# A change to a kernel

A Trainium2 kernel in raw Bass. Each change is traced through the code before it is run; then its result is given, and at the end why.

## The inputs

The reference program's inputs, by name, type and shape:

~~~text
x: float32 [16, 256, 256]
ctx_1024: float32 [16, 77, 256]
L0_attn_w_qkv: float32 [768, 256]
L0_attn_w_out: float32 [256, 256]
L0_attn_b_out: float32 [256]
L0_xattn_Wq: float32 [256, 256]
L0_xattn_bq: float32 [256]
L0_xattn_Wk: float32 [256, 256]
L0_xattn_bk: float32 [256]
L0_xattn_Wv: float32 [256, 256]
L0_xattn_bv: float32 [256]
L0_ffn_ln1_weight: float32 [256]
L0_ffn_ln1_bias: float32 [256]
L0_ffn_ln2_weight: float32 [256]
L0_ffn_ln2_bias: float32 [256]
L0_ffn_qkv_weight: float32 [384, 256]
L0_ffn_proj_weight: float32 [256, 256]
L0_ffn_router_weight: float32 [8, 256]
L0_ffn_moe_w1: float32 [8, 256, 512]
L0_ffn_moe_w2: float32 [8, 512, 256]
~~~

## The kernel

This version passes the check below. Parts that the changes do not touch are left out, as marked.

~~~python
from contextlib import ExitStack
import numpy as np
import concourse.bass as bass
from concourse import mybir
F32 = mybir.dt.float32
F32R = mybir.dt.float32r
BF16 = mybir.dt.bfloat16
I32 = mybir.dt.int32
U32 = mybir.dt.uint32
ALU = mybir.AluOpType
ACT = mybir.ActivationFunctionType
AX = mybir.AxisListType.X
P = 128
B, N, D = 16, 256, 256
TOKENS = B * N
C = D // P
T = N // P
HD = 16
CTX = 77
H, KV = 16, 4
REP = H // KV
NI = 4
SENDS = 3
GROUPS = TOKENS // P // NI
TILES = TOKENS // P
E, F = 8, 512
# ... lines 27 to 29 left out
MOE_TILES = 2 * TOKENS // P + E - 1
EPS = 1e-5
LOW = -1e38
BIG = 3.4028234663852886e38
class Steps:
    def __init__(self, eng, sem):
        self.eng, self.sem, self.base, self.n = eng, sem, 0, 0
    def mark(self, ins):
        ins.then_inc(self.sem, 1)
        self.n += 1
        return self.base + self.n
    def need(self, value):
        self.eng.wait_ge(self.sem, value)
    def need_apart(self, value):
        wait_apart(self.eng, self.sem, value)
    def chain(self, ins):
        self.need(self.mark(ins))
# ... lines 47 to 53 left out
def wait(eng, sem, value):
    if not isinstance(value, int) or value > 0:
        eng.wait_ge(sem, value)
def wait_apart(eng, sem, value):
    eng.wait_ge(sem, value)
    eng.nop(nofuse=True)
def bcast(ap, shape):
    return ap.to_broadcast(shape)
class Batch:
    def __init__(self, turn, par):
        self.turn, self.par, self.n = turn, par, turn * 2 + par
    def off(self, d):
        return Batch(self.turn + (self.par + d) // 2, (self.par + d) % 2)
    @property
    def there(self):
        return not isinstance(self.n, int) or 0 <= self.n < B
def upto(n):
    return min(n, B) if isinstance(n, int) else n
class Memory:
    def __init__(self, nc, stack, prefix):
        self.nc, self.stack, self.prefix = nc, stack, prefix
    def sb(self, name, shape, dt=F32):
        return self.stack.enter_context(self.nc.sbuf_tensor(f"{self.prefix}_{name}", shape, dt))
    def ps(self, name, shape):
        return self.stack.enter_context(self.nc.psum_tensor(f"{self.prefix}_{name}", shape, F32))
    def sem(self, name):
        return self.stack.enter_context(self.nc.semaphore(f"{self.prefix}_{name}"))
# ... lines 81 to 84 left out
        ins = nc.tensor.matmul(out, a_lo, b_hi, start=False, stop=(stop and i == len(pairs) - 1))
    return ins
def layer_norm_stats(steps, nc, rows, stats, mv, to_pool):
    k = rows.shape[1]
    for t in range(k):
        last = steps.mark(nc.vector.bn_stats(stats[:, t, :], rows[:, t, :]))
    steps.need_apart(last)
    for t in range(k):
        ins = nc.vector.bn_aggr(mv[:, t, :], stats[:, t, :])
        if t < k - 1:
            steps.mark(ins)
    ins.then_inc(to_pool, 1)
# ... lines 97 to 202 left out
def two_attentions(nc, mem_all, dram, const, kept, keep):
    with ExitStack() as stack:
# ... lines 205 to 208 left out
        resid, x2_out = keep["resid"], keep["x2_out"]
# ... lines 210 to 227 left out
        xv = m.sb("xv", [CTX, D])
        sc = m.sb("sc", [P, T, CTX])
        top = m.sb("top", [P, T])
        prob = m.sb("prob", [P, T, CTX])
# ... lines 232 to 243 stand in the diff
        p_kv = [m.ps(f"p_kv{t}", [P, 2 * D]) for t in range(T)]
        p_num = [m.ps("p_num_v", [P, 2 * D]), m.ps("p_num_p", [P, 2 * D])]
        p_v, p_p = p_num
        p_out = p_att = m.ps("p_out_att", [P, 2, D])
        p_o = m.ps("p_o", [P, T, D])
        x_t_in = kept["x_t_in"]
        x_tok_in, ctx_in = ([m.sem(f"{n}{i}") for i in range(2)] for n in ("x_tok_in", "ctx_in"))
        s_ready, var_ready, var_done, rstd_ready = (
            [m.sem(f"{n}{i}") for i in range(2)] for n in ("s_ready", "var_ready", "var_done", "rstd_ready"))
# ... lines 253 to 262 stand in the diff
            for j in repeat(B // 2 - 3):
                step(Batch(j + 2, 0))
                step(Batch(j + 2, 1))
            for b in range(B - 2, B + 3):
                step(Batch(b // 2, b % 2))
# ... lines 268 to 272 left out
        with nc.Block() as block:
            @block.sync
            def _(sp):
                def load_x_t(k):
                    wait(sp, x_split, k.n - 1)
                    sp.dma_start(x_t[k.par][:, :, :], dram["x_t"][:, :, bass.ds(k.n * N, N)]).then_inc(x_t_in[k.par], 16)
                def load_later_weights():
                    for name in ("ln1_w", "ln1_b", "ln2_w", "ln2_b"):
                        sp.dma_start(keep[name][:, :], dram[name]).then_inc(keep["weights_in"], 16)
                    for name in ("w_qkv2", "w_router"):
                        sp.dma_start(keep[name][:, :, :], dram[name]).then_inc(keep["weights_in"], 16)
                    for half in range(2):
                        sp.dma_start(keep["w_proj"][half * P // 2:(half + 1) * P // 2, :, :], dram["w_proj"])\
                          .then_inc(keep["weights_in"], 16)
                def load_experts(k):
                    sp.dma_start(keep["w1"][:, k.n:k.n + 1, :], dram["moe_w1_rows"][:, k.n:k.n + 1, :])\
                      .then_inc(keep["experts_in"], 16)
                    sp.dma_start(keep["w2"][:, 2 * k.n:2 * k.n + 2, :], dram["moe_w2_rows"][:, 2 * k.n:2 * k.n + 2, :])\
                      .then_inc(keep["experts_in"], 16)
                def load(k):
                    if k.off(2).there:
                        load_x_t(k.off(2))
                    wait(sp, s_ready[0], k.n - 1)
                    sp.dma_start(x_tok[k.par][:, :, :], dram["x_rows"][:, bass.ds(k.n * T, T), :])\
                      .then_inc(x_tok_in[k.par], 16)
                    wait(sp, v_mm, k.n - 1)
                    sp.dma_start(ctx_b[k.par][:, :, :], dram["ctx_t"][:, :, bass.ds(k.n * CTX, CTX)])\
                      .then_inc(ctx_in[k.par], 16)
# ... lines 301 to 317 stand in the diff
                    ins = nc.gpsimd.memset(v[i][:, :, :, P:P + 1], 1.0)
                ins.then_inc(ones_set, 1)
                pool.wait_ge(weights_in, 48)
                def root(which, turns):
                    wait_apart(pool, var_ready[which], turns)
                    nc.gpsimd.tensor_scalar(var[which][:, :], mv[which][:, :, 1], EPS, None, ALU.add).then_inc(var_done[which], 1)
                    pool.wait_ge(var_done[which], turns)
                    nc.gpsimd.tensor_tensor(rstd[which][:, :], var[which][:, :], const["minus_half"][:, 0:T], ALU.pow)\
                      .then_inc(rstd_ready[which], 1)
# ... lines 327 to 330 left out
                def step(k):
                    ahead, nxt, pre, old = k.off(2), k.off(1), k.off(-1), k.off(-2)
                    if pre.there:
                        root(0, pre.n + 1)
                        pool.wait_ge(x1_ready, pre.n + 1)
                        wait(pool, s_ready[1], pre.n - 1)
                        nc.gpsimd.tensor_tensor(x1_bv[pre.par][:, :, :], x1[pre.par][:, :, :],
                                                bcast(b_v[:, :].unsqueeze(1), [P, T, D]), ALU.add).then_inc(x1_bv_ready, 1)
                    if nxt.there:
                        pool.wait_ge(x_tok_in[nxt.par], nxt.turn * 16 + 16)
                        nc.gpsimd.tensor_tensor(x_tok[nxt.par][:, :, :], x_tok[nxt.par][:, :, :],
                                                bcast(b_out[:, :].unsqueeze(1), [P, T, D]), ALU.add).then_inc(bias_added, 1)
                    if ahead.there:
                        x_low(ahead)
                    if old.there:
# ... lines 346 to 353 stand in the diff
            def _(act):
                def q_features(k):
                    act.wait_ge(q_mm, k.n + 1)
# ... lines 357 to 359 left out
                def kv_features(k, t):
                    act.wait_ge(kv_mm, k.n * T + t + 1)
                    if t == 0:
                        wait(act, k_ready, k.n)
# ... lines 364 to 376 left out
                def x1_t_copy(k):
                    act.wait_ge(x1_t_mm, k.n + 1)
                    wait(act, s_mm, k.n)
                    nc.scalar.activation(x1_t[:, :, :], p_x1[:, :, :], ACT.Copy).then_inc(x1_t_ready, 1)
                def exponentials(k):
                    act.wait_ge(sc_ready, k.n + 1)
                    wait(act, p_t_mm, k.n)
                    for t in range(T):
                        nc.scalar.activation(prob[:, t, :], sc[:, t, :], ACT.Exp, bias=top[:, t:t + 1],
                                             accum_out=total[k.par][:, t:t + 1]).then_inc(exp_done, 1)
                def prob_t_copy(k):
                    act.wait_ge(p_t_mm, k.n + 1)
                    wait(act, o_mm, k.n)
                    nc.scalar.activation(prob_t[:, :, :], p_p[0:CTX, 0:T * P].rearrange("p (t n) -> p t n", t=T),
                                         ACT.Copy).then_inc(prob_t_ready, 1)
                def xv_copy(k):
                    act.wait_ge(v_mm, k.n + 1)
                    nc.scalar.activation(xv[:, :], p_v[0:CTX, 0:D], ACT.Copy).then_inc(xv_ready, 1)
                def normalise_and_store(k):
# ... lines 396 to 402 stand in the diff
                    ahead, nxt, pre, old, older = k.off(2), k.off(1), k.off(-1), k.off(-2), k.off(-3)
                    if old.there:
                        prob_t_copy(old)
                        xv_copy(old)
# ... lines 407 to 425 left out
            def _(dve):
                steps = Steps(dve, dve_step)
                def q_combine(k):
                    dve.wait_ge(q_exp, k.n + 1)
                    wait(dve, num_mm, k.n - 1)
                    nc.vector.scalar_tensor_tensor(q[k.par][:, :, :].rearrange("p c n -> p (c n)"), e_q[:, :], 1.0, r_q[:, :],
                                                   ALU.min, ALU.add).then_inc(q_ready, 1)
                def k_combine(n):
                    dve.wait_ge(kv_act, n.n * T + T)
                    wait(dve, sum_mm, n.n - 1)
                    nc.vector.scalar_tensor_tensor(k[n.par][:, :, :], e_k[:, :, :], 1.0, r_k[:, :, :],
                                                   ALU.min, ALU.add).then_inc(k_ready, 1)
# ... lines 438 to 449 left out
                def divide(n):
                    dve.wait_ge(num_mm, n.n + 1)
                    products = [p_num[t][:, 0:C * (P + P // HD)].rearrange("p (c e) -> p c e", c=C) for t in range(T)]
                    for t in range(T):
                        last = steps.mark(nc.vector.tensor_scalar(den[:, t, :].rearrange("p (c h) -> p c h", c=C),
# ... lines 455 to 511 left out
                def step(n):
                    nxt, pre, old = n.off(1), n.off(-1), n.off(-2)
# ... lines 514 to 535 left out
            def _(pe):
# ... lines 537 to 546 left out
                def project_kv(n, t):
                    wait(pe, kv_act, (n.n - 1) * T + t + 1)
                    rows = slice(t * P, (t + 1) * P)
# ... lines 550 to 581 left out
                def project_out(n):
                    pe.wait_ge(att_split, n.n + 1)
                    for t in range(T):
                        rows = slice(t * P, (t + 1) * P)
# ... lines 586 to 628 left out
                def step(n):
                    nxt, pre, old = n.off(1), n.off(-1), n.off(-2)
# ... lines 631 to 657 left out
class Banks:
    def __init__(self, m, name, banks, order):
        self.banks = [m.ps(f"{name}{i}", [P, 512]) for i in range(banks)]
        self.full = [m.sem(f"{name}_full{i}") for i in range(banks)]
        self.free = [m.sem(f"{name}_free{i}") for i in range(banks)]
# ... lines 663 to 668 left out
        bank, turn = self.turn(*what)
# ... lines 670 to 672 left out
        bank, turn = self.turn(*what)
# ... lines 674 to 679 left out
        bank, turn = self.turn(*what)
        eng.wait_ge(self.free[bank], turn + 1)
def send_rows(nc, dram, keep, g, tiles):
    for u in tiles:
        for k in range(2):
            nc.gpsimd.indirect_dma_start(
                out=dram["dispatched"], out_offset=bass.IndirectOffsetOnAxis(ap=keep["slot_u"][g % SENDS][:, u, k:k + 1], axis=0),
                in_=keep["xh2"][g % SENDS][:, u, :], in_offset=None).then_inc(keep["scattered"][g % SENDS], 16)
def batch_axis_attention(nc, mem_all, dram, const, keep):
    BLK = P // B
    HALF = P // 2
    with ExitStack() as stack:
        m = Memory(nc, stack, "ba")
# ... lines 693 to 703 stand in the diff
        k_diag = [m.sb(f"k_diag{i}", [P, 2, BLK, KV, B]) for i in range(2)]
        v_turned = m.sb("v_turned", [P, BLK, 2, KV, B])
        v_diag = [m.sb(f"v_diag{i}", [P, BLK, P]) for i in range(2)]
        prob = [m.sb(f"prob{i}", [P, 32, B]) for i in range(2)]
# ... lines 708 to 710 left out
        h_rows = m.sb("h_rows", [P, NI, D])
# ... lines 712 to 720 left out
        masked = m.sb("masked", [P, NI, 2, E])
        hot = m.sb("hot", [P, NI, 2, E])
        slot = m.sb("slot", [P, NI, 2])
        tokens = m.sb("tokens", [P, TILES])
# ... lines 725 to 731 stand in the diff
        for n in range(-2, GROUPS + 1):
            for what, g, parts in (("s", n, 2), ("kv", n + 1, 1), ("q", n + 1, 2), ("p", n, 2), ("x", n + 2, 2), ("o", n, 2),
                                   ("v", n + 1, 2), ("a", n, 2), ("h", n - 1, 2)):
# ... lines 735 to 741 stand in the diff
        with nc.Block() as block:
            @block.gpsimd
            def _(pool):
                done = s["pool_const"]
                nc.gpsimd.iota(experts[:, :], [[1, E]], base=0, channel_multiplier=0,
                               allow_small_or_imprecise_dtypes=True).then_inc(done, 1)
                nc.gpsimd.iota(segments[:, :], [[SEGMENT, E]], base=0, channel_multiplier=0,
                               allow_small_or_imprecise_dtypes=True).then_inc(done, 1)
                nc.gpsimd.memset(picked[:, NI, :], 0.0).then_inc(done, 1)
                nc.gpsimd.memset(count[:, :], 0.0).then_inc(done, 1)
                nc.gpsimd.memset(one_e[:, :], 1.0).then_inc(done, 1)
                nc.gpsimd.memset(tail[:, :, :], 0.0).then_inc(done, 1)
                nc.gpsimd.iota(tail_no[:, :], [[P, 2]], base=2 * TOKENS, channel_multiplier=1,
                               allow_small_or_imprecise_dtypes=True).then_inc(done, 1)
                nc.gpsimd.iota(tile_no[:, :], [[1, MOE_TILES]], base=0, channel_multiplier=0,
                               allow_small_or_imprecise_dtypes=True).then_inc(done, 1)
                nc.gpsimd.iota(tokens[:, :], [[1, TILES]], base=0, channel_multiplier=TILES,
                               allow_small_or_imprecise_dtypes=True).then_inc(done, 1)
                pool.wait_ge(done, 9)
# ... lines 761 to 788 stand in the diff
                pool.wait_ge(s["keep_done"], GROUPS * 2)
# ... lines 790 to 812 stand in the diff
                        nc.scalar.activation(out[:, c], bank[:, :], ACT.Identity, bias=bias[:, c:c + 1], scale=scale[:, c:c + 1])\
                          .then_inc(free, 1)
                def x_turned(g):
# ... lines 816 to 832 left out
                def exponential(g, i):
                    act.wait_ge(s["shift_done"], 2 * g + i + 1)
                    nc.scalar.activation(prob[i][:, :, :], prob[i][:, :, :], ACT.Exp).then_inc(s["exp_done"], 1)
# ... lines 836 to 882 left out
                        gates(n - 2)
                    if there(n - 1):
                        second_rows(n - 1)
# ... lines 886 to 907 stand in the diff
                    if g >= 2:
                        for i in range(2):
                            bank_of.wait_full(dve, "s", g - 2, i)
                    for ip in range(2):
                        src = bank[:, ip * P:(ip + 1) * P].rearrange("p (b t) -> p b t", b=BLK).unsqueeze(2)
                        ins = nc.vector.tensor_tensor(k_diag[g % 2][:, ip, :, :, :], bcast(src, [P, BLK, KV, B]),
                                                      bcast(own_kv[:, :].unsqueeze(1).unsqueeze(3), [P, BLK, KV, B]), ALU.mult)
                        if ip == 0:
                            steps.mark(ins)
                    ins.then_inc(s["k_ready"], 1)
                def values(g):
# ... lines 919 to 930 left out
                    dve.sem_inc(s["v_turned"], 1)
                def score_top(g, i):
# ... lines 933 to 937 left out
                    shifted_scores = steps.mark(nc.vector.tensor_tensor(
                        prob[i][:, :, :], scores, bcast(top[i][:, :].unsqueeze(2), [P, 32, B]), ALU.subtract))
                    steps.need(shifted_scores)
                    dve.sem_inc(free, 1)
                    dve.sem_inc(s["shift_done"], 1)
                def normalise_prob(g, i):
                    dve.wait_ge(s["exp_done"], 2 * g + i + 1)
                    steps.chain(nc.vector.tensor_reduce(total[i][:, :], prob[i][:, :, :], AX, ALU.add))
                    steps.chain(nc.vector.reciprocal(rec[i][:, :], total[i][:, :]))
                    nc.vector.tensor_tensor(prob[i][:, :, :], prob[i][:, :, :],
                                            bcast(rec[i][:, :].unsqueeze(2), [P, 32, B]), ALU.mult).then_inc(s["prob_ready"], 1)
                added = {}
                def add(g, i):
                    bank, free = bank_of.read(dve, "a", g, i)
# ... lines 952 to 958 stand in the diff
                    dve.sem_inc(s["h_ready"], 1)
                def route_pick(g):
                    if g == 0:
                        dve.wait_ge(s["pool_const"], 11)
                    dve.wait_ge(s["logits_mm"], g + 1)
                    steps.need_apart(steps.mark(nc.vector.tensor_copy(logits[:, :, :],
                                                                      p_r[:, 0:NI * E].rearrange("p (u e) -> p u e", e=E))))
                    for u in range(NI):
                        last = steps.mark(nc.vector.max(best[:, u, :], logits[:, u, :]))
                    steps.need_apart(last)
                    leader = best[:, :, 0:1]
                    wait(dve, s["slots_ready"], g)
                    steps.mark(nc.vector.tensor_tensor(shifted[:, :, 0:E], logits[:, :, :], bcast(leader, [P, NI, E]),
# ... lines 972 to 975 left out
                    for u in range(NI):
                        last = steps.mark(nc.vector.max_index(best_at[:, u, :], best[:, u, :], logits[:, u, :]))
                    steps.need(last)
                    rows = xh2[g % SENDS]
# ... lines 980 to 982 left out
                    for k in range(2):
                        last = steps.mark(nc.vector.tensor_tensor(hot[:, :, k, :], bcast(chosen[:, :, k:k + 1], [P, NI, E]),
# ... lines 985 to 988 left out
                def route_slots(g):
                    dve.wait_ge(s["gates_exp"], g + 1)
                    steps.chain(nc.vector.tensor_reduce(gate_sum[:, :], shifted[:, :, 0:E], AX, ALU.add))
                    steps.chain(nc.vector.reciprocal(gate_rec[:, :], gate_sum[:, :]))
                    steps.mark(nc.vector.tensor_tensor(xh2[g % SENDS][:, :, D + 3:D + 5], shifted[:, :, E:E + 2],
                                                       bcast(gate_rec[:, :].unsqueeze(2), [P, NI, 2]), ALU.mult))
                    dve.wait_ge(s["place_mm"], g + 1)
                    places = p_r[:, NI * E:(2 * NI + 1) * E].rearrange("p (u e) -> p u e", e=E)
                    steps.chain(nc.vector.tensor_tensor(place[:, :, :], places[:, 0:NI, :],
                                                        bcast(count[:, :].unsqueeze(1), [P, NI, E]), ALU.add))
                    steps.mark(nc.vector.tensor_tensor(count[:, :], places[:, NI, :], count[:, :], ALU.add))
                    steps.chain(nc.vector.tensor_tensor(place[:, :, :], place[:, :, :],
                                                        bcast(segments[:, :].unsqueeze(1), [P, NI, E]), ALU.add))
                    steps.chain(nc.vector.tensor_tensor(masked[:, :, :, :], bcast(place[:, :, :].unsqueeze(2), [P, NI, 2, E]),
                                                        hot[:, :, :, :], ALU.mult))
# ... lines 1004 to 1011 stand in the diff
                        normalise_prob(n, 0)
                        normalise_prob(n, 1)
                    if there(n + 1):
                        keys(n + 1)
                        values(n + 1)
                    if there(n - 1) and n < GROUPS:
# ... lines 1018 to 1025 stand in the diff
                        if n == GROUPS - 1:
                            second_statistics(n)
                    if there(n - 2):
                        route_slots(n - 2)
                dve.wait_ge(s["keep_done"], GROUPS * 2)
            @block.tensor
            def _(pe):
                ident = const["identity"]
                pe.wait_ge(keep["weights_in"], 128)
                def turn_rows(g, what, ready, rows):
                    pe.wait_ge(ready, g + 1)
# ... lines 1037 to 1058 left out
                def scores(g):
                    pe.wait_ge(s["k_ready"], g + 1)
# ... lines 1061 to 1078 left out
                def turn_prob(g, i):
                    pe.wait_ge(s["prob_ready"], 2 * g + i + 1)
# ... lines 1081 to 1085 left out
                def turn_values(g):
                    pe.wait_ge(s["v_turned"], g + 1)
# ... lines 1088 to 1158 left out
def experts(nc, mem_all, dram, const, keep):
    with ExitStack() as stack:
        m = Memory(nc, stack, "ex")
        count, experts, segments, one_e, tile_no = (keep[n] for n in ("count", "experts", "segments", "one_e", "tile_no"))
        n_tiles, up_to, before = m.sb("n_tiles", [P, E]), m.sb("up_to", [P, E]), m.sb("before", [P, E])
# ... lines 1164 to 1167 left out
        wide, hot_t = m.sb("wide", [P, MOE_TILES, E]), m.sb("hot_t", [P, MOE_TILES, E])
# ... lines 1169 to 1191 left out
        s = {n: m.sem(n) for n in names}
        xm_in = [m.sem(f"xm_in{i}") for i in range(2)]
        ym_out = [m.sem(f"ym_out{i}") for i in range(2)]
# ... lines 1195 to 1199 left out
        TURNS = [(0, 2), (2, 2)] + [(first, WIDEST) for first in range(4, TILES - 4, WIDEST)] + [(TILES - 4, 2), (TILES - 2, 2)]
# ... lines 1201 to 1205 left out
        var_ready, var_done, rstd_ready, shift_ready, out_ready = (
            m.sem(n) for n in ("var_ready", "var_done", "rstd_ready", "shift_ready", "out_ready"))
        y_in = [m.sem(f"y_in{i}") for i in range(DEPTH)]
        out_stored = [m.sem(f"out_stored{i}") for i in range(2)]
        def end_sync(sp):
            for par in range(2):
                sp.wait_ge(ym_out[par], 16 * (LAST // 2 + 1 - par))
            for j, (first, wide) in enumerate(TURNS):
                i = j % DEPTH
                wait(sp, out_ready, j - DEPTH + 1)
# ... lines 1216 to 1218 left out
        def end_pool(pool):
            for j, (first, wide) in enumerate(TURNS):
                par = j % 2
                wait_apart(pool, var_ready, j + 1)
                wait(pool, shift_ready, j - 1)
# ... lines 1224 to 1227 left out
                nc.gpsimd.tensor_tensor(en_rstd[par][:, 0:wide], en_var[par][:, 0:wide], const["minus_half"][:, 0:wide], ALU.pow)\
                  .then_inc(rstd_ready, 1)
        def end_vector(dve, steps):
            V = nc.vector
            def move_mean(j):
                par, wide = j % 2, TURNS[j][1]
                dve.wait_ge(rstd_ready, j + 1)
                wait(dve, out_ready, j - 1)
                V.scalar_tensor_tensor(en_shift[par][:, 0:wide], en_mv[par][:, 0:wide, 0], -1.0, en_rstd[par][:, 0:wide],
                                       ALU.mult, ALU.mult).then_inc(shift_ready, 1)
            for j, (first, wide) in enumerate(TURNS):
                i, par = j % DEPTH, j % 2
# ... lines 1240 to 1246 stand in the diff
                    move_mean(j - 1)
            move_mean(len(TURNS) - 1)
        def end_scalar(act):
            for j, (first, wide) in enumerate(TURNS):
                i, par = j % DEPTH, j % 2
                act.wait_ge(shift_ready, j + 1)
                wait(act, out_stored[par], j // 2 * 16)
                for t in range(wide):
                    ins = nc.scalar.activation(out_rows[:, par, t, :], y_rows[:, i, 0, t, :], ACT.Identity,
                                               bias=en_shift[par][:, t:t + 1], scale=en_rstd[par][:, t:t + 1])
                ins.then_inc(out_ready, 1)
                act.wait_ge(out_ready, j + 1)
                act.dma_start(dram["out_group"][:, :, first:first + wide, :], out_rows[:, par, 0:wide, :])\
# ... lines 1260 to 1276 left out
        with nc.Block() as block:
            @block.sync
            def _(sp):
                sp.wait_ge(s["tails_ready"], 1)
                with sp.Fori(0, E) as e:
                    row = sp.value_load(tail_i[0:1, bass.ds(e, 1)], min_val=0, max_val=E * SEGMENT - 2 * P)
                    sp.dma_start(dram["dispatched"][bass.ds(row, 2 * P), :].rearrange("(t p) d -> p t d", p=P),
                                 keep["tail"][:, :, :]).then_inc(s["tails_out"], 16)
                sp.wait_ge(s["tails_out"], 16 * E)
                for i in range(SENDS):
                    sp.wait_ge(keep["scattered"][i], (GROUPS + SENDS - 1 - i) // SENDS * NI * 2 * 16)
                sp.wait_ge(s["table_ready"], 1)
                def load(t, par):
                    row = sp.value_load(first_i[0:1, bass.ds(t, 1)], min_val=0, max_val=E * SEGMENT - P)
                    wait(sp, s["x_mm"], t - 1)
                    wait(sp, s["token_ready"], t - 1)
                    sp.dma_start(xm[par][:, :], dram["dispatched"][bass.ds(row, P), :]).then_inc(xm_in[par], 16)
# ... lines 1294 to 1317 left out
            def _(act):
# ... lines 1319 to 1325 left out
                def x_copy(t, par):
                    act.wait_ge(s["x_mm"], t + 1)
                    wait(act, s["x_split"], t - 1)
                    for c in range(C):
                        ins = nc.scalar.activation(xm_t[par][:, c, :], p_x[:, c, :], ACT.Identity,
                                                   bias=keep["ln2_b"][:, c:c + 1], scale=keep["ln2_w"][:, c:c + 1])
# ... lines 1332 to 1341 left out
                def first(turn, t, par):
# ... lines 1343 to 1356 left out
            def _(dve):
                V = nc.vector
                steps = Steps(dve, s["dve_step"])
# ... lines 1360 to 1426 left out
                def first(turn, t, par):
# ... lines 1428 to 1451 left out
            def _(pe):
# ... lines 1453 to 1486 left out
                def first(turn, t, par):
# ... lines 1488 to 1510 left out
def constants(nc, m, dram):
    const = {
        "identity": m.sb("identity", [P, P]),
        "head_mask": m.sb("head_mask", [P, 8]),
        "minus_half": m.sb("minus_half", [P, NI]),
# ... lines 1516 to 1523 left out
    step, dve_step = m.sem("const_step"), m.sem("const_dve_step")
    with nc.Block() as block:
        @block.gpsimd
        def _(pool):
            nc.gpsimd.memset(identity[:, :], 0.0).then_inc(step, 1)
            nc.gpsimd.memset(head_mask[:, :], 1.0).then_inc(step, 1)
            nc.gpsimd.memset(const["minus_half"][:, :], -0.5).then_inc(step, 1)
            nc.gpsimd.memset(prefix[:, :], 1.0).then_inc(step, 1)
            nc.gpsimd.memset(const["ones"][:, :], 1.0).then_inc(step, 1)
# ... lines 1533 to 1559 left out
def decoder_kernel(nc, dram):
    with ExitStack() as stack:
# ... lines 1562 to 1564 left out
        rows = "(t p) d -> p t d"
        dram = dict(dram)
        dram["x_rows"] = dram["x"].rearrange(rows, p=P)
        dram["moe_w1_rows"] = dram["moe_w1"].rearrange("p e c f -> p (e c) f")
        dram["moe_w2_rows"] = dram["moe_w2"].rearrange("p e k h -> p (e k) h")
        dram["dispatched"] = scratch("dispatched", [E * SEGMENT, ROW])
        dram["results"] = scratch("results", [2 * TOKENS + 2 * P, D])
        dram["results_of"] = [dram["results"][k * TOKENS:(k + 1) * TOKENS, :].rearrange("(p i) d -> p i d", p=P)
# ... lines 1573 to 1579 stand in the diff
        keep |= {name: m.sb(name, [P, C]) for name in ("ln1_w", "ln1_b", "ln2_w", "ln2_b")}
        with ExitStack() as attention_stack:
            n = Memory(nc, attention_stack, "shared")
            kept = {"w_qkv_hi": n.sb("w_qkv_hi", [P, C, 3 * D], F32R), "w_qkv_lo": n.sb("w_qkv_lo", [P, C, 3 * D], F32R),
                    "w_out_hi": n.sb("w_out_hi", [P, C, D], F32R), "w_out_lo": n.sb("w_out_lo", [P, C, D], F32R),
                    "w_v": n.sb("w_v", [P, C, D]),
                    "x_t": [n.sb(f"x_t{i}", [P, C, N]) for i in range(2)], "x_t_in": [n.sem(f"x_t_in{i}") for i in range(2)],
                    "b_out": n.sb("b_out", [P, D]), "b_v": n.sb("b_v", [P, D]), "qk": n.sb("qk", [P, C, B * CTX]),
                    "k_bias": n.sb("k_bias", [P, B * CTX]), "weights_in": n.sem("weights_in")}
            context_keys(nc, m, dram, const, kept)
            two_attentions(nc, m, dram, const, kept, keep)
        keep |= {
            "xh2": [m.sb(f"xh2{i}", [P, NI, ROW]) for i in range(SENDS)],
# ... lines 1593 to 1599 left out
            "scattered": [m.sem(f"scattered{i}") for i in range(SENDS)],
# ... lines 1601 to 1650 left out
~~~

## The check

Each version is built for the chip and then run in the instruction-level simulator with its race detector on. The run must end, and the outputs must be finite and agree with the reference within bounds. A version can fail by a data race, a semaphore race, a deadlock, NaN or inf, wrong values, a read of memory that it has not written, or a refusal by the build. The simulator fills memory that was never written with NaN and refuses most reads of bytes that still belong to an earlier tile.

## Change 1, to the kernel above

~~~diff
--- before.py
+++ after.py
@@ -232,12 +232,13 @@
         total = [m.sb(f"total{i}", [P, T]) for i in range(2)]
         total_rec = m.sb("total_rec", [P, T])
         prob_t = m.sb("prob_t", [CTX, T, P])
-        x2 = [m.sb(f"x2_{i}", [P, T, D]) for i in range(2)]
+        x2 = [m.sb(f"x2_{i}", [P, T, D + 1]) for i in range(2)]
         s = [m.sb(f"s{i}", [P, T, D]) for i in range(2)]
         stats = [m.sb(f"stats{i}", [P, T, 6]) for i in range(2)]
         mv = [m.sb(f"mv{i}", [P, T, 2]) for i in range(2)]
         var = [m.sb(f"var{i}", [P, T]) for i in range(2)]
         scaled_mean, shift = m.sb("scaled_mean", [P, T]), m.sb("shift", [P, T])
+        own_var = m.sb("own_var", [P, T])
         rstd = [m.sb(f"rstd{i}", [P, T]) for i in range(2)]
         p_sum = p_x1 = m.ps("p_sum_x1", [P, C, N])
         p_q = p_s = m.ps("p_q_s", [P, C, N])
@@ -253,10 +254,10 @@
         (ones_set, q_mm, kv_mm, sum_mm, num_mm, out_mm, q_exp, kv_act, att_mm, q_ready, k_ready, diag_ready, att_ready, att_high, att_split, x_high,
          x_split,
          bias_added, x1_ready, x1_bv_ready, x1_t_mm, s_mm, p_t_mm, v_mm, o_mm, x1_t_ready, sc_ready, exp_done,
-         prob_t_ready, xv_ready, x2_ready, mean_scaled, shift_ready, dve_step) = (m.sem(n) for n in (
+         prob_t_ready, xv_ready, x2_ready, mean_scaled, shift_ready, own_var_step, x2_scale_ready, dve_step) = (m.sem(n) for n in (
              "ones_set", "q_mm", "kv_mm", "sum_mm", "num_mm", "out_mm", "q_exp", "kv_act", "att_mm", "q_ready", "k_ready",
              "diag_ready", "att_ready", "att_high", "att_split", "x_high", "x_split", "bias_added", "x1_ready", "x1_bv_ready", "x1_t_mm", "s_mm", "p_t_mm", "v_mm",
-             "o_mm", "x1_t_ready", "sc_ready", "exp_done", "prob_t_ready", "xv_ready", "x2_ready", "mean_scaled", "shift_ready", "dve_step"))
+             "o_mm", "x1_t_ready", "sc_ready", "exp_done", "prob_t_ready", "xv_ready", "x2_ready", "mean_scaled", "shift_ready", "own_var_step", "x2_scale_ready", "dve_step"))
         def pipeline(step, repeat):
             for b in range(-1, 4):
                 step(Batch(b // 2, b % 2))
@@ -301,17 +302,19 @@
                     load_experts(k)
                 def place_rows(k):
                     sp.wait_ge(x2_ready, k.n + 1)
+                    sp.wait_ge(x2_scale_ready, k.n + 1)
                     for t in range(T):
                         eighths = slice(t * P // T + k.n, (t + 1) * P // T, B)
                         sp.dma_start(resid[eighths, :, :], x2[k.par][:, t, :]).then_inc(x2_out[k.par], 16)
                 load(Batch(0, 0))
                 load(Batch(0, 1))
                 load_later_weights()
-                for n in range(2, B + 3):
+                BEHIND = 5
+                for n in range(2, B + BEHIND):
                     if n < B:
                         load(Batch(n // 2, n % 2))
-                    if n >= 3:
-                        place_rows(Batch((n - 3) // 2, (n - 3) % 2))
+                    if n >= BEHIND:
+                        place_rows(Batch((n - BEHIND) // 2, (n - BEHIND) % 2))
             @block.gpsimd
             def _(pool):
                 for i in range(2):
@@ -346,8 +349,18 @@
                         root(1, old.n + 1)
                         pool.wait_ge(rstd_ready[1], old.n + 1)
                         nc.gpsimd.tensor_tensor(scaled_mean[:, :], mv[1][:, :, 0], rstd[1][:, :], ALU.mult).then_inc(mean_scaled, 1)
+                        nc.gpsimd.tensor_tensor(own_var[:, :], mv[1][:, :, 1], rstd[1][:, :], ALU.mult).then_inc(own_var_step, 1)
                         wait_apart(pool, mean_scaled, old.n + 1)
                         nc.gpsimd.tensor_scalar(shift[:, :], scaled_mean[:, :], -1.0, None, ALU.mult).then_inc(shift_ready, 1)
+                        done = old.n * 3
+                        pool.wait_ge(own_var_step, done + 1)
+                        nc.gpsimd.tensor_tensor(own_var[:, :], own_var[:, :], rstd[1][:, :], ALU.mult).then_inc(own_var_step, 1)
+                        wait_apart(pool, own_var_step, done + 2)
+                        nc.gpsimd.tensor_scalar(own_var[:, :], own_var[:, :], EPS, None, ALU.add).then_inc(own_var_step, 1)
+                        pool.wait_ge(own_var_step, done + 3)
+                        wait(pool, x2_out[old.par], old.turn * T * 16)
+                        nc.gpsimd.tensor_tensor(x2[old.par][:, :, D], own_var[:, :], const["minus_half"][:, 0:T], ALU.pow)\
+                          .then_inc(x2_scale_ready, 1)
                 x_low(Batch(0, 0))
                 pipeline(step, plain_repeat(pool))
             @block.scalar
@@ -396,7 +409,7 @@
                     wait(act, x2_out[k.par], k.turn * T * 16)
                     act.wait_ge(shift_ready, k.n + 1)
                     for t in range(T):
-                        ins = nc.scalar.activation(x2[k.par][:, t, :], s[1][:, t, :], ACT.Identity,
+                        ins = nc.scalar.activation(x2[k.par][:, t, 0:D], s[1][:, t, :], ACT.Identity,
                                                    bias=shift[:, t:t + 1], scale=rstd[1][:, t:t + 1])
                     ins.then_inc(x2_ready, 1)
                 def step(k):
@@ -693,11 +706,9 @@
         w_qkv, w_proj, w_router, ln1_w, ln1_b, ln2_w, ln2_b = (
             keep[n] for n in ("w_qkv2", "w_proj", "w_router", "ln1_w", "ln1_b", "ln2_w", "ln2_b"))
         prefix, ones, ident_b, hidden_keys, own_kv = (const[n] for n in ("prefix", "ones", "ident_b", "hidden_keys", "own_kv"))
-        stats_x, stats_h = m.sb("stats_x", [P, NI, 6]), m.sb("stats_h", [P, NI, 6])
-        mv_x, mv_h = m.sb("mv_x", [P, NI, 2]), m.sb("mv_h", [P, NI, 2])
+        stats_h, mv_h = m.sb("stats_h", [P, NI, 6]), m.sb("mv_h", [P, NI, 2])
         var, mean = m.sb("var", [P, NI]), m.sb("mean", [P, NI])
-        rstd_x, rstd_h = m.sb("rstd_x", [P, NI]), m.sb("rstd_h", [P, NI])
-        shift_x, shift_h = m.sb("shift_x", [P, NI]), m.sb("shift_h", [P, NI])
+        rstd_h, shift_h = m.sb("rstd_h", [P, NI]), m.sb("shift_h", [P, NI])
         xh1 = m.sb("xh1", [P, NI, D])
         xn_t = m.sb("xn_t", [P, C, NI * P])
         q_t = [m.sb(f"q_t{i}", [P, 2, BLK, REP, B]) for i in range(2)]
@@ -725,7 +736,7 @@
         tail_no = m.sb("tail_no", [P, 2])
         xh2, slot_u, count, experts, segments, one_e, tile_no, tail = (
             keep[n] for n in ("xh2", "slot_u", "count", "experts", "segments", "one_e", "tile_no", "tail"))
-        resid = keep["resid"]
+        resid, x2_out = keep["resid"], keep["x2_out"]
         def there(g):
             return 0 <= g < GROUPS
         order = []
@@ -735,7 +746,7 @@
                 order += [(what, g, i) for i in range(parts) if there(g)]
         bank_of = Banks(m, "bank", 7, order)
         p_r = m.ps("p_r", [P, 512])
-        names = ("pool_const x_var h_var x_rstd h_rstd xh1_ready k_ready v_turned shift_done exp_done prob_ready "
+        names = ("pool_const h_var h_rstd xh1_ready k_ready v_turned shift_done exp_done prob_ready "
                  "h_ready keep_done xh2_ready logits_mm shifted_ready gates_exp picked_ready place_mm slots_ready "
                  "pool_step dve_step").split()
         s = {n: m.sem(n) for n in names}
@@ -761,28 +772,26 @@
                 nc.gpsimd.memset(tail[:, :, D + 1:D + 3], -1.0).then_inc(done, 1)
                 nc.gpsimd.tensor_copy(tail[:, :, D:D + 1], tail_no[:, :].unsqueeze(2)).then_inc(done, 1)
                 steps = Steps(pool, s["pool_step"])
-                def root(which, g, mv, rstd, shift):
-                    wait_apart(pool, s[f"{which}_var"], g + 1)
-                    steps.chain(nc.gpsimd.tensor_scalar(var[:, :], mv[:, :, 1], EPS, None, ALU.add))
-                    wait(pool, s["xh1_ready" if which == "x" else "xh2_ready"], g)
-                    steps.chain(nc.gpsimd.tensor_tensor(rstd[:, :], var[:, :], const["minus_half"][:, :], ALU.pow))
-                    steps.chain(nc.gpsimd.tensor_tensor(mean[:, :], mv[:, :, 0], rstd[:, :], ALU.mult))
-                    nc.gpsimd.tensor_scalar(shift[:, :], mean[:, :], -1.0, None, ALU.mult).then_inc(s[f"{which}_rstd"], 1)
+                def root(g):
+                    wait_apart(pool, s["h_var"], g + 1)
+                    steps.chain(nc.gpsimd.tensor_scalar(var[:, :], mv_h[:, :, 1], EPS, None, ALU.add))
+                    wait(pool, s["xh2_ready"], g)
+                    steps.chain(nc.gpsimd.tensor_tensor(rstd_h[:, :], var[:, :], const["minus_half"][:, :], ALU.pow))
+                    steps.chain(nc.gpsimd.tensor_tensor(mean[:, :], mv_h[:, :, 0], rstd_h[:, :], ALU.mult))
+                    nc.gpsimd.tensor_scalar(shift_h[:, :], mean[:, :], -1.0, None, ALU.mult).then_inc(s["h_rstd"], 1)
                 def scatter(g, tiles):
                     wait_apart(pool, s["slots_ready"], g + 1)
                     send_rows(nc, dram, keep, g, tiles)
                 def residual(g):
                     pool.wait_ge(s["h_ready"], 2 * g + 2)
                     for i in range(2):
-                        rows = resid[:, g * NI + 2 * i:g * NI + 2 * i + 2, :]
+                        rows = resid[:, g * NI + 2 * i:g * NI + 2 * i + 2, 0:D]
                         nc.gpsimd.tensor_tensor(rows, rows, h_rows[:, 2 * i:2 * i + 2, :], ALU.add).then_inc(s["keep_done"], 1)
-                for n in range(-2, GROUPS + 2):
-                    if there(n + 2):
-                        root("x", n + 2, mv_x, rstd_x, shift_x)
+                for n in range(1, GROUPS + 2):
                     if there(n - 3) and n < GROUPS:
                         scatter(n - 3, range(0, 3))
                     if there(n - 1):
-                        root("h", n - 1, mv_h, rstd_h, shift_h)
+                        root(n - 1)
                         residual(n - 1)
                     if there(n - 3):
                         scatter(n - 3, range(3 if n < GROUPS else 0, NI))
@@ -790,23 +799,26 @@
             @block.scalar
             def _(act):
                 act.wait_ge(keep["weights_in"], 128)
-                def normalise(g, which, rows, out, rstd, shift, ready):
-                    act.wait_ge(s[f"{which}_rstd"], g + 1)
-                    for u in range(NI):
-                        ins = nc.scalar.activation(out[:, u, 0:D], rows(u), ACT.Identity, bias=shift[:, u:u + 1],
-                                                   scale=rstd[:, u:u + 1])
-                    ins.then_inc(ready, 1)
+                for par in range(2):
+                    act.wait_ge(x2_out[par], B // 2 * T * 16)
                 def first_rows(g):
                     if g >= 1:
                         for c in range(C):
                             bank_of.wait_full(act, "x", g - 1, c)
-                    normalise(g, "x", lambda u: resid[:, g * NI + u, :], xh1, rstd_x, shift_x, s["xh1_ready"])
+                    for u in range(NI):
+                        rows = resid[:, g * NI + u, :]
+                        ins = nc.scalar.activation(xh1[:, u, :], rows[:, 0:D], ACT.Identity, scale=rows[:, D:D + 1])
+                    ins.then_inc(s["xh1_ready"], 1)
                 def second_rows(g):
                     wait(act, keep["scattered"][g % SENDS], g // SENDS * NI * 2 * 16)
                     if g >= SENDS:
                         for c in range(C):
                             bank_of.wait_full(act, "h", g - SENDS, c)
-                    normalise(g, "h", lambda u: h_rows[:, u, :], xh2[g % SENDS], rstd_h, shift_h, s["xh2_ready"])
+                    act.wait_ge(s["h_rstd"], g + 1)
+                    for u in range(NI):
+                        ins = nc.scalar.activation(xh2[g % SENDS][:, u, 0:D], h_rows[:, u, :], ACT.Identity,
+                                                   bias=shift_h[:, u:u + 1], scale=rstd_h[:, u:u + 1])
+                    ins.then_inc(s["xh2_ready"], 1)
                 def turned(g, what, out, scale, bias, ready):
                     for c in range(C):
                         bank, free = bank_of.read(act, what, g, c)
@@ -886,22 +898,10 @@
             @block.vector
             def _(dve):
                 steps = Steps(dve, s["dve_step"])
-                def statistics(rows, stats, mv, ready):
-                    for u in range(NI):
-                        last = steps.mark(nc.vector.bn_stats(stats[:, u, :], rows(u)))
-                    steps.need_apart(last)
-                    for u in range(NI):
-                        ins = nc.vector.bn_aggr(mv[:, u, :], stats[:, u, :])
-                        if u < NI - 1:
-                            steps.mark(ins)
-                    ins.then_inc(ready, 1)
-                def first_statistics(g):
-                    wait(dve, s["x_rstd"], g)
-                    statistics(lambda u: resid[:, g * NI + u, :], stats_x, mv_x, s["x_var"])
                 def second_statistics(g):
                     wait(dve, s["h_rstd"], g)
                     steps.need(added[g])
-                    statistics(lambda u: h_rows[:, u, :], stats_h, mv_h, s["h_var"])
+                    layer_norm_stats(steps, nc, h_rows, stats_h, mv_h, s["h_var"])
                 def keys(g):
                     bank_of.wait_full(dve, "kv", g, 0)
                     bank = bank_of.banks[bank_of.turn("kv", g, 0)[0]]
@@ -952,7 +952,7 @@
                     wait(dve, s["keep_done"], 2 * g)
                     wait(dve, s["xh2_ready"], g)
                     h = h_rows[:, :, :].rearrange("p (y i) d -> p y i d", i=2)[:, :, i, :]
-                    x = resid[:, g * NI:(g + 1) * NI, :].rearrange("p (y i) d -> p y i d", i=2)[:, :, i, :]
+                    x = resid[:, g * NI:(g + 1) * NI, 0:D].rearrange("p (y i) d -> p y i d", i=2)[:, :, i, :]
                     added[g] = steps.mark(nc.vector.tensor_tensor(h, bank[:, :].rearrange("p (y d) -> p y d", y=2), x, ALU.add))
                     steps.need(added[g])
                     dve.sem_inc(free, 1)
@@ -1004,8 +1004,8 @@
                     steps.chain(nc.vector.tensor_reduce(slot[:, :, :], masked[:, :, :, :], AX, ALU.add))
                     nc.vector.tensor_copy(slot_u[g % SENDS][:, :, :], slot[:, :, :]).then_inc(s["slots_ready"], 1)
                 for par in range(2):
-                    dve.wait_ge(keep["x2_out"][par], B // 2 * T * 16)
-                for n in range(-3, GROUPS + 2):
+                    dve.wait_ge(x2_out[par], B // 2 * T * 16)
+                for n in range(-1, GROUPS + 2):
                     if there(n):
                         score_top(n, 0)
                         score_top(n, 1)
@@ -1018,8 +1018,6 @@
                         second_statistics(n - 1)
                     if there(n - 2):
                         route_pick(n - 2)
-                    if there(n + 3):
-                        first_statistics(n + 3)
                     if there(n):
                         add(n, 0)
                         add(n, 1)
@@ -1240,7 +1238,7 @@
                 rows, more = y_rows[:, i, 0, 0:wide, :], y_rows[:, i, 1, 0:wide, :]
                 dve.wait_ge(y_in[i], (j // DEPTH + 1) * 32)
                 steps.chain(V.tensor_tensor(rows, rows, more, ALU.add))
-                steps.chain(V.tensor_tensor(rows, rows, keep["resid"][:, first:first + wide, :], ALU.add))
+                steps.chain(V.tensor_tensor(rows, rows, keep["resid"][:, first:first + wide, 0:D], ALU.add))
                 wait(dve, shift_ready, j - 1)
                 layer_norm_stats(steps, nc, rows, en_stats[par], en_mv[par], var_ready)
                 if j > 0:
@@ -1573,7 +1571,7 @@
                               for k in range(2)]
         dram["out_group"] = dram["out"].rearrange("(t b i) d -> b t i d", t=B, b=P // B)
         const = constants(nc, m, dram)
-        keep = {"resid": m.sb("resid", [P, TILES, D]), "x2_out": [m.sem(f"x2_out{i}") for i in range(2)],
+        keep = {"resid": m.sb("resid", [P, TILES, D + 1]), "x2_out": [m.sem(f"x2_out{i}") for i in range(2)],
                 "w1": m.sb("w1", [P, E * C, F]), "w2": m.sb("w2", [P, E * K4, D]), "experts_in": m.sem("experts_in"),
                 "w_qkv2": m.sb("w_qkv2", [P, C, (REP + 2) * KV * HD]),
                 "w_proj": m.sb("w_proj", [P, REP, D]), "w_router": m.sb("w_router", [P, C, E]), "weights_in": m.sem("weights_in")}
~~~

### Trace

1. The hunks, in the diff's order.
- `x2[i]` grows from [P, T, D] to [P, T, D + 1], that is 2 x 257 floats per partition. `own_var` [P, T] is new.
- The semaphores `own_var_step` and `x2_scale_ready` are added to both the tuple of names and the list of strings.
- `place_rows` gains a wait on `x2_scale_ready`. The sync loop places rows 5 batches behind, not 3.
- The Pool `old` block gains four instructions: variance times rstd, times rstd again, plus EPS, and a pow into `x2[old.par][:, :, D]`.
- `normalise_and_store` writes only columns 0:D.
- `batch_axis_attention` drops `stats_x`, `mv_x`, `rstd_x`, `shift_x`, and the semaphores `x_var` and `x_rstd`. It binds `x2_out`.
- Pool `root` serves only "h", `residual` slices 0:D, and the loop starts at 1.
- ScalarE waits on `x2_out`. `first_rows` scales by column D, and `second_rows` is written out.
- VectorE loses `statistics` and `first_statistics`, uses `layer_norm_stats`, slices `resid` in `add`, and starts its loop at -1.
- `experts` slices `resid` 0:D, and `resid` becomes [P, 32, 257].

2. Arithmetic of the new scale. The first LayerNorm of the batch-axis stage acted on `x2 = s*rstd + shift` with `shift = -mean*rstd`. That row has mean 0 apart from rounding, and variance `var*rstd*rstd`. The four instructions give `(var*rstd*rstd + EPS)^-0.5`. Is `mv[1][:, :, 1]` still the raw variance? `root` writes var+EPS into `var[which]`, not into `mv`, so it is raw. With mean 0, `Identity` with that scale and no shift equals the removed normalisation. The values agree.

3. `own_var_step` counts. Batch 0: `done = 0`; op1 makes 1, the wait is 1; op2 makes 2, the wait is 2; the EPS add makes 3, the wait is 3. Batch 7: `done = 21`, waits 22, 23, 24. Batch 15: `done = 45`, waits 46 to 48. Every increment is Pool's own and each is awaited before the next, so no other increment can meet a wait. The read-after-write steps on `own_var` each have their wait.

4. Is `own_var` overwritten by batch n+1's op1 while batch n's pow still reads it? The pow increments `x2_scale_ready`, which Pool never awaits. Between them stands `root(1, ...)`, with `pool.wait_ge(var_done[which], turns)` on a later Pool instruction. The Trainium skill's GPSIMD Engine Reference says an instruction completes when all eight cores are done, and that each core finishes its share of N before starting N+1. A later instruction's completion therefore covers the pow. The same wait stands between op2's read of `rstd[1]` and the next pow into `rstd[1]`. The elementwise work also stays on each core's own partitions.

5. New read of `mv[1][:, :, 1]` by op1. Could VectorE's next `bn_aggr` overwrite it? VectorE's guard is in left-out lines. Op1 is issued before the `shift` instruction, so `shift_ready` covers it by step 4's argument, and `x2_ready` follows through `act.wait_ge(shift_ready, k.n + 1)`. ScalarE reads the single buffer `s[1]` until `x2_ready`, so a correct rewrite of `s[1]`, and the statistics after it, must come behind that. The exact line is not printed. A guard on `mean_scaled` alone would be weaker, but the reuse of `s[1]` already needs the stronger order.

6. Writes and reads of `x2`. Pool's column write waits `x2_out[old.par] >= old.turn * 32`. Batch 4 has turn 2 and waits 64, that is batches 0 and 2 placed. ScalarE has the same wait for columns 0:D. The two engines write disjoint elements: per row 0..255 against 256, and 257..512 against 513. `place_rows` now waits for both `x2_ready` and `x2_scale_ready`, so all 257 columns are written before the DMA. The next same-parity batch cannot be issued before these 32 increments arrive, so the `x2_out` count is never shared by two batches.

7. DMA shapes. `eighths` for t = 0, k.n = 3 is 3, 19, 35, 51, four partitions. The destination has 4 x 32 x 257 = 32896 elements and the source 128 x 257 = 32896. Row order is preserved. Runs are 1028 bytes, and no SBUF pattern steps partitions in a later dimension.

8. Does the later placement deadlock? Pool step k, with old = k-2, waits for the placement of batch k-4. That comes at sync n = k+1, after `load(k+1)`, which needs `x_split >= k+2`, `s_ready[0] >= k` and `v_mm >= k`. For k = 4: `x_split >= 6`, `s_ready[0] >= 4`, `v_mm >= 4`.
- `x_low(ahead)` runs before the wait. The calls are batch 0, then 1 at step -1, up to 6 at step 4. Batches 0 to 5 have had theirs by step 3.
- `root(0, pre.n + 1)` in the same step already needs batch 3's first statistics, so `s_ready[0]` is met.
- `v_mm` for batch 3 is the tight one. ScalarE consumes it at the head of step 5 with `xv_copy(old)`. Apart from the column D write itself, everything Pool supplies for step 4 (`x1_bv`, the bias addition, `x_low`, `rstd[0]`, `rstd[1]`, `shift`) is issued before the blocking wait. Only that write and the products of Pool step 5 are held back.

The PE step body is left out. A cycle would need the matmul of batch 3's values to stand behind a product of Pool step 5, such as batch 4's x1. ScalarE takes batch 3's values before it can copy x1 of batch 4. No printed line closes such a cycle.

9. ScalarE's own wait for `x2_out`. Its step names `older = k.off(-3)`, and the pipeline runs to step B+2 = 18, where `older` is 15, which fits storing at `older`; the call itself is left out. Step k then waits for the placement of k-5 at sync n = k, whose load needs `v_mm >= k-1`. That is batch k-2, taken by `xv_copy(old)` at the head of the same step. If the store were at `old`, the wait would be tighter. The reach of the pipeline speaks against that.

10. Ends of the sync loop. n runs 2 to 20, with placements 0 at n = 5 through 15 at n = 20. All 16 are placed. From n = 16 no load stands in front. `x2_out[par]` ends at 8 x 32 = 256, which is `B // 2 * T * 16`.

11. `first_rows` reads columns 0:D and D of `resid`. ScalarE formerly had `x_rstd` in front of this read; now it waits both `x2_out` semaphores at 256, after every DMA has landed. `xh1` reuse is still held by `wait_full(act, "x", g - 1, c)`. Could Pool's `residual(g)` overwrite rows first? It waits `h_ready >= 2g+2`, raised only after the attention of group g, which consumes `xh1`. The [P, 1] fp32 scale at a 1028-byte row pitch is 4-byte aligned.

12. Loop bounds with GROUPS = 8. VectorE at n = -1 runs `keys(0)` and `values(0)`; the two removed trips ran only first statistics. Pool at n = 1 runs `root(0)` and `residual(0)`; earlier trips had only the x root. Pool ends at n = 9 with `scatter(6)`; before that, n = 8 does root and residual of 7. `scatter(n - 3)` leaves group 7 to lines not shown, as before. In the printed lines every wait on `x_var` and `x_rstd` went with its increment.

13. `layer_norm_stats(steps, nc, h_rows, ...)` takes `rows.shape[1] = 4`, and gives the same marks and final `h_var` increment as the removed helper. `h_rstd >= g` still protects `mv_h`. `rstd_h` and `shift_h` are protected by `xh2_ready >= g` before the pow.

14. Space and operands. `resid` adds 128 bytes per partition, `x2` 16 and `own_var` 8; the total cannot be formed, and the growth is small. Pool's new operands are all SBUF. Its pow, multiply and add forms already appear in `root`.

15. Weighing. No certain fault was met. The riskiest new access is Pool's write of column D of `x2`, closed by `wait(pool, x2_out[old.par], old.turn * T * 16)` and by `sp.wait_ge(x2_scale_ready, k.n + 1)`. The remaining doubts are a cycle through `v_mm` in the unseen PE order (D), then the unseen guard of `mv[1]` (B). The forecast is a pass.

Verdict before the run: it passes the check (chance of passing: 82 in 100).

### Result

The version passed the check. It also gave the right result on a Trainium2 chip.

## Why change 1 passed

A near version failed with a data race:

~~~text
RaceCondition: Single-core race (core 0)
WRITE(at_mv1) without proper synchronization with prior op READ(at_mv1) which is Pool instruction #215, but this WRITE is only synchronized with Pool instructions through #214.
Prior Instruction I-748 :  PL TensorTensor out=[dt.float32@at_own_var_set:[[2, 128], [1, 2]]] in=[dt.float32@at_mv1_set+1:[[4, 128], [2, 2]], dt.float32@at_rstd1_set:[[2, 128], [1, 2]]] op=AluOpType.mult  update:S[at_own_var_step]++1
Current Instruction I-1689 : DVE BNStatsAggregate out=[dt.float32@at_mv1_set:[[4, 128], [1, 2]]] in=[dt.float32@at_stats1_set:[[12, 128], [1, 6]]]  update:S[at_dve_step]++1
~~~

From that version to this one:

~~~diff
--- before.py
+++ after.py
@@ -350,8 +350,8 @@
                         pool.wait_ge(rstd_ready[1], old.n + 1)
                         nc.gpsimd.tensor_tensor(scaled_mean[:, :], mv[1][:, :, 0], rstd[1][:, :], ALU.mult).then_inc(mean_scaled, 1)
+                        nc.gpsimd.tensor_tensor(own_var[:, :], mv[1][:, :, 1], rstd[1][:, :], ALU.mult).then_inc(own_var_step, 1)
                         wait_apart(pool, mean_scaled, old.n + 1)
                         nc.gpsimd.tensor_scalar(shift[:, :], scaled_mean[:, :], -1.0, None, ALU.mult).then_inc(shift_ready, 1)
                         done = old.n * 3
-                        nc.gpsimd.tensor_tensor(own_var[:, :], mv[1][:, :, 1], rstd[1][:, :], ALU.mult).then_inc(own_var_step, 1)
                         pool.wait_ge(own_var_step, done + 1)
                         nc.gpsimd.tensor_tensor(own_var[:, :], own_var[:, :], rstd[1][:, :], ALU.mult).then_inc(own_var_step, 1)
~~~

The riskiest place is the added Pool read of `mv[1][:, :, 1]` against VectorE's next `bn_aggr` into `mv[1]`. No printed wait names that read: `own_var_step` is awaited by Pool alone. What keeps it right is position: op1 is issued before `nc.gpsimd.tensor_scalar(shift[:, :], ...).then_inc(shift_ready, 1)`. The skill's GPSIMD page says that each core finishes its share of one instruction before the next, and that completion needs all eight cores. So the completion of `shift` covers op1.

The near version issued op1 just after `shift`. Its message names the pair: the READ by Pool #215, with output `at_own_var` and an increment of `at_own_var_step`, and the `BNStatsAggregate` that writes `at_mv1`, synchronized only through #214. By the issue order #214 is likely `shift`. The likely route is `shift_ready`, then ScalarE's `act.wait_ge(shift_ready, k.n + 1)`, `x2_ready`, and VectorE's reuse of `s[1]`; VectorE's wait is left out. Moving op1 ahead of `shift` puts it inside the order that VectorE already observes.

The deciding rule is that a wait on a compute instruction's increment covers the compute that engine issued earlier, not what it issued later. It comes from the message, with the skill page in support. This version passed in the simulator and gave the right result on a chip; no chip run of the near version is shown.

The trace in hindsight. The forecast was right. Step 5 decided it: it names op1's read of `mv[1]`, places op1 before `shift`, and follows `shift_ready` to `x2_ready`. The near version's message agrees with this.



Step 5 left VectorE's guard open because the line is left out; the pass and "through #214" settle that the order exists, though not the line that carries it. Step 8 (PE order), step 9 (where the store is called) and step 12 (who scatters group 7) also rested on left-out lines; the pass settles that none of them hangs. Step 15 put the write of column D first, while the near version broke at the `mv[1]` read.

To carry over. When a Pool read of a shared buffer is added and the overwriting engine waits only on an existing later signal, check that the read is issued before the Pool instruction that carries that signal; one place after it leaves the read unordered.
